# A change to a kernel

A Trainium2 kernel in raw Bass. Each change is traced through the code before it is run; then its result is given, and at the end why.

## The inputs

From the reference program:

~~~python
kernel_name = 'mk_xattn_ffn_d1_seqx_r8_ee8f6a'
~~~

The reference program's inputs, by name, type and shape:

~~~text
x: float32 [4, 256, 128]
ctx_1024: float32 [4, 256, 128]
L0_xattn_Wq: float32 [128, 128]
L0_xattn_bq: float32 [128]
L0_xattn_Wk: float32 [128, 128]
L0_xattn_bk: float32 [128]
L0_xattn_Wv: float32 [128, 128]
L0_xattn_bv: float32 [128]
L0_xattn_Er: float32 [256, 8]
L0_ffn_gate: float32 [128, 8]
L0_ffn_W1: float32 [8, 128, 256]
L0_ffn_b1: float32 [8, 256]
L0_ffn_W2: float32 [8, 256, 128]
L0_ffn_b2: float32 [8, 128]
~~~

## The kernel

This version passes the check below. Parts that the changes do not touch are left out, as marked.

~~~python
from contextlib import ExitStack
import numpy as np
from concourse import mybir
F32 = mybir.dt.float32
BF16 = mybir.dt.bfloat16
ALU = mybir.AluOpType
ACT = mybir.ActivationFunctionType
AX = mybir.AxisListType
B, S, D, H, DH = 4, 256, 128, 16, 8
E, HID = 8, 256
P = 128
TILES = B * S // P
ROWS = 8
GROUPS = 4
BLOCK = ROWS * GROUPS
BLOCKS = B * S // BLOCK
PER_BATCH = S // BLOCK
PER_TILE = P // BLOCK
CHUNKS = 2 * E
HALF = H // 2
HP = HALF * DH
MASK_W = GROUPS * BLOCK
MASKED = -1e30
EPS = 1e-5
SCALE = float(DH) ** -0.5
TIE = 1.2e-38
HT_BUFS = 3
PARTS_FROM = 3
def shape_constants():
    part = np.arange(P)
    row_mask = (part[:, None] % ROWS == np.arange(ROWS)).astype(np.float32)
    head_mask = (part[:, None] // DH == np.arange(H)).astype(np.float32)
    mask_rows = (np.arange(ROWS)[:, None] == np.tile(np.arange(ROWS), HALF)).astype(np.float32)
    row = ROWS * np.arange(GROUPS)[None, :, None] + np.arange(ROWS)[:, None, None]
    after = np.where(np.arange(BLOCK)[None, None, :] > row, MASKED, 0.0).astype(np.float32)
    mask = np.concatenate([mask_rows, after.reshape(ROWS, GROUPS * BLOCK)], axis=1)
    i, j = np.meshgrid(np.arange(E), np.arange(E), indexing="ij")
    tie = np.broadcast_to(np.where(j < i, TIE, 0.0).astype(np.float32).reshape(1, E * E), (P, E * E))
    wide = np.concatenate([np.eye(P, dtype=np.float32), row_mask, head_mask, tie], axis=1)
    return {"const_wide": np.ascontiguousarray(wide), "const_mask": mask}
def window(k, g):
    return GROUPS * BLOCK * k * (k + 1) // 2 + g * BLOCK * (k + 1)
WINDOWS = window(PER_BATCH, 0)
def er_windows(er):
    padded = [np.pad(er.T, ((0, 0), (r, BLOCK - r))) for r in range(ROWS)]
    shifted = np.concatenate(padded)
    cuts = []
    for k in range(PER_BATCH):
        for g in range(GROUPS):
            row0 = BLOCK * k + ROWS * g
            cuts.append(shifted[:, S - 1 - row0:S - 1 - row0 + BLOCK * (k + 1)])
    return np.ascontiguousarray(np.concatenate(cuts, axis=1))
ORDER = [(b, k) for b in range(B) for k in range(PER_BATCH)]
TILE_OF = [2 * b + k // PER_TILE for b, k in ORDER]
FIRST_BLOCK = [TILE_OF.index(u) for u in range(TILES)]
LAST_BLOCK = [max(n for n in range(BLOCKS) if TILE_OF[n] == u) for u in range(TILES)]
JOBS = [[2 * b, 2 * b + 1] for b in range(B)]
def units_of(n):
    keys = BLOCK * (ORDER[n][1] + 1)
    return [(c, c * P, min(P, keys - c * P)) for c in range((keys + P - 1) // P)]
def together(n):
    return {0: 4, 1: 2}.get(ORDER[n][1], 1)
def pitch(n):
    return BLOCK * (ORDER[n][1] + 1) if together(n) > 1 else S
LAG = 1
FFN_AFTER = [8 * b + 12 + 2 * LAG for b in range(B - 2)]
IN_PARTS = [k >= PARTS_FROM for _, k in ORDER]
def parts_count(n):
    return sum(IN_PARTS[:n + 1])
TURN_AT = {n: [] for n in range(BLOCKS)}
TURN_IN_FFN = {n: [] for n in FFN_AFTER + [BLOCKS - 1]}
for _n in range(BLOCKS):
    _in = [f for f in TURN_IN_FFN if _n <= f < _n + LAG]
    (TURN_IN_FFN[_in[0]] if _in else TURN_AT[_n + LAG]).append(_n)
UNITS_BEFORE = [0]
for _n in range(BLOCKS):
    UNITS_BEFORE.append(UNITS_BEFORE[-1] + len(units_of(_n)))
def by_act(n, c):
    return c == 1 or (n >= PER_BATCH and ORDER[n][1] == PER_BATCH - 1)
BY_ACT = [by_act(_n, c) for _n in range(BLOCKS) for c, _, _ in units_of(_n)]
def copies_count(unit, by_act):
    return sum(who == by_act for who in BY_ACT[:unit + 1])
KV, LN_T, Q, Q_T, ROWS_0, ROWS_1, ROWS_2, ROWS_3 = range(8)
VALUES_T, LN2_T, GATE = range(3)
VW = 32
WARM = (6, 2, 0, 2, 2, 0, 4, 4)
ER_CHUNKS = ((0, 1), (1, 2), (2, 3), (3, 5), (5, PER_BATCH))
PREP_AT = [[(n // PER_BATCH + 1, n % PER_BATCH)] if n // PER_BATCH + 1 < B else [] for n in range(BLOCKS)]
VALUES_AT = {LAST_BLOCK[_u] + 2 - _u % 2 + LAG: _u for _u in range(TILES - 1)}
TILE_AT = [[] for n in range(BLOCKS)]
for _j in range(B):
    TILE_AT[LAST_BLOCK[2 * _j] + 3 + LAG].append((_j, VALUES_T, 2 * _j))
for _j in range(B - 1):
    for _i, _job_step in ((0, (_j, VALUES_T, 2 * _j + 1)), (2, (_j, LN2_T, None)), (3, (_j, GATE, None))):
        TILE_AT[LAST_BLOCK[2 * _j + 1] + 2 + LAG + _i].append(_job_step)
def done_count(b, step):
    return 8 * b + 1 + (step if b or step >= ROWS_0 else (LN_T, Q, Q_T, KV).index(step))
def copied_count(b, step):
    return done_count(b, step) - 4 * b
def tile_count(j, step, u=None):
    before = sum(len(tiles) + 2 for tiles in JOBS[:j])
    return before + (JOBS[j].index(u) + 1 if step == VALUES_T else len(JOBS[j]) + step)
def build(nc, t):
    ctx = ExitStack()
    with ctx:
        def sb(name, shape, dt=F32):
            return ctx.enter_context(nc.sbuf_tensor(name, shape, dt))
        def ps(name, shape, dt=F32):
            return ctx.enter_context(nc.psum_tensor(name, shape, dt))
        def sem(name):
            return ctx.enter_context(nc.semaphore(name))
# ... lines 112 to 119 left out
        windows = sb("windows", [P, 2, WINDOWS])
        mask_sb = sb("mask_sb", [ROWS, HP + MASK_W])
        mask_bf = sb("mask_bf", [P, HP + MASK_W], BF16)
        wide = sb("wide", [P, P + ROWS + H + E * E])
        ident = wide[:, 0:P]
        row_mask = wide[:, P:P + ROWS]
        head_mask = wide[:, P + ROWS:P + ROWS + H]
        tie_tri = wide[:, P + ROWS + H:].rearrange("p (i j) -> p i j", i=E)
        w1 = sb("w1", [D, E, HID])
        w2 = sb("w2", [P, CHUNKS, D])
        b1_col = sb("b1_col", [P, CHUNKS])
        b2_all = sb("b2_all", [P, E, D])
        gate_sb = sb("gate_sb", [D, E])
        stats = sb("stats", [P, TILES, 6])
        mean_var = sb("mean_var", [P, TILES, 2])
        var_eps = sb("var_eps", [P, TILES])
        rstd = sb("rstd", [P, TILES])
        minus_half = sb("minus_half", [P, TILES])
        centre = sb("centre", [D, D])
        wqc = sb("wqc", [D, D])
        xT = sb("xT", [D, S])
        kT = sb("kT", [D, B, S])
        v_one = sb("v_one", [P, TILES, H, VW])
        q_sb = sb("q_sb", [P, 2, D])
        qT = sb("qT", [D, 2, P])
        q_expand = sb("q_expand", [P, 2, HALF, 2, ROWS * DH])
        q_mix = sb("q_mix", [P, 2, 2, 2, P // ROWS, HALF, ROWS])
        neg_max = sb("neg_max", [P, 4, GROUPS])
        probs = sb("probs", [P, 3, GROUPS * S])
        probsT = sb("probsT", [P, 3, H, P])
        inv_sum = sb("inv_sum", [P, H])
        pv_sb = sb("pv_sb", [P, 2, H // 4, P])
        attn = sb("attn", [P, H, DH])
        x1 = sb("x1", [P, TILES, D])
        stats2 = sb("stats2", [P, 2, 6])
        mean_var2 = sb("mean_var2", [P, 2, 2])
        var_eps2 = sb("var_eps2", [P, 2])
        rstd2 = sb("rstd2", [P, 2])
        xn2 = sb("xn2", [P, 2, D])
        xn2T = sb("xn2T", [D, TILES, P])
        logits = sb("logits", [P, 2, E])
        sorted8 = sb("sorted8", [P, 2, E])
# ... lines 162 to 180 left out
        def h_ps(b, i):
            return sc[b < len(FFN_AFTER)][:, 2 * i:2 * i + 2, :]
        def o_ps(b, i):
            return sc[b >= len(FFN_AFTER)][:, 2 * i, :].rearrange("p (s d) -> p s d", d=D)
        k0_ps = sc[1][:, 0, :]
        def prep_bank(b, step):
            if b:
                return prep_ps
            return {KV: tile_ps, LN_T: prep_ps, Q: pt[0], Q_T: pt[1],
                    ROWS_0: sc[1][:, 0:2, :].rearrange("p g n -> p (g n)"),
                    ROWS_1: sc[1][:, 2:4, :].rearrange("p g n -> p (g n)"),
                    ROWS_2: tile_ps, ROWS_3: pt[1]}[step]
        def turned_operands(n, c):
            k = ORDER[n][1]
            q0 = BLOCK * (k % PER_TILE)
            keys = units_of(n)[c][2]
            bank = pt[(UNITS_BEFORE[n] + c) % 2]
            m = together(n)
            out = probsT[0:keys, k // PER_TILE + c, :, q0:q0 + BLOCK].rearrange("p h (g r) -> p g h r", r=ROWS)
            return [(out[:, j::m, :, :],
                     bank[j * keys:(j + 1) * keys, 0:GROUPS // m * P].rearrange("p (g h r) -> p g h r", h=H, r=ROWS))
                    for j in range(m)]
        def expand_operands(s, half):
            shape = [P, HALF, ROWS, DH]
            q = q_sb[:, s, half * HP:(half + 1) * HP].rearrange("p (h d) -> p h d", d=DH)
            return (q_expand[:, s, :, 1 - half, :].rearrange("p h (r d) -> p h r d", r=ROWS),
                    q.unsqueeze(2).to_broadcast(shape), row_mask.unsqueeze(1).unsqueeze(3).to_broadcast(shape))
        def heads_operands(b, s, half, g0, g1):
            rows = slice(HP * half, HP * (half + 1))
            shape = [HP, g1 - g0, HALF, ROWS]
            q = qT[rows, s, ROWS * g0:ROWS * g1].rearrange("p (g r) -> p g r", r=ROWS)
            mask = head_mask[rows, HALF * half:HALF * (half + 1)]
            return (q_mix[rows, b % 2, s, half, g0:g1, :, :], q.unsqueeze(2).to_broadcast(shape),
                    mask.unsqueeze(1).unsqueeze(3).to_broadcast(shape))
        def rows_operands(b, i, half):
            rows = slice(HP * (1 - half), HP * (2 - half))
            src = prep_bank(b, ROWS_0 + i)[rows, :].rearrange("p (h g r) -> p g h r", h=4, r=ROWS)
            h0 = 4 * (i % 2)
            return q_mix[rows, b % 2, i // 2, half, :, h0:h0 + 4, :], src
        def spread_operands(b, k, half):
            keys = BLOCK * (k + 1)
            rows = slice(HP * half, HP * (half + 1))
            out = windows[rows, half, window(k, 0):window(k + 1, 0)].rearrange("p (g n) -> p g n", g=GROUPS)
            return out, kT[rows, b, 0:keys].unsqueeze(1).to_broadcast([HP, GROUPS, keys])
        x_loaded = sem("x_loaded")
        rest_loaded = sem("rest_loaded")
        const_loaded = sem("const_loaded")
        er_loaded = {k0: sem(f"er_loaded_{k0}") for k0, _ in ER_CHUNKS}
        mask_loaded = sem("mask_loaded")
        wqkv_loaded = sem("wqkv_loaded")
        ctx_loaded = sem("ctx_loaded")
        bias_loaded = sem("bias_loaded")
        ffn_loaded = sem("ffn_loaded")
        stored = sem("stored")
# ... lines 235 to 243 left out
        probs_zeroed = sem("probs_zeroed")
        prep_done = sem("prep_done")
        prep_copied = sem("prep_copied")
        rows_copied = sem("rows_copied")
        expanded0 = sem("expanded0")
        expanded = sem("expanded")
        mask_zeroed = sem("mask_zeroed")
        mask_ready = sem("mask_ready")
        first_spread = sem("first_spread")
        spread = [sem(f"spread_{k}") for k in range(PER_BATCH)]
        k0_copied = sem("k0_copied")
        half2_copied = sem("half2_copied")
        heads0_ready = sem("heads0_ready")
        first_half_ready = sem("first_half_ready")
        heads_ready = sem("heads_ready")
        first_scored = sem("first_scored")
        first_max_ready = sem("first_max_ready")
        scores_done = sem("scores_done")
        max_ready = sem("max_ready")
        exp_done = sem("exp_done")
        turned = sem("turned")
        turned_copied = sem("turned_copied")
        act_copied = sem("act_copied")
        pv_done = sem("pv_done")
        pv_copied = sem("pv_copied")
        pv_used = sem("pv_used")
        var2_ready = sem("var2_ready")
        rstd2_ready = sem("rstd2_ready")
        xn2_ready = sem("xn2_ready")
        tile_done = sem("tile_done")
        tile_copied = sem("tile_copied")
# ... lines 275 to 281 left out
        dve_chain = sem("dve_chain")
        block = ctx.enter_context(nc.Block())
        @block.sync
        def _(sp):
            x_in = t["x"].rearrange("b (s p) d -> p (b s) d", p=P)
            out = t["out"].rearrange("b (s p) d -> p (b s) d", p=P)
            sp.dma_start(x_sb[:, 0:2, :], x_in[:, 0:2, :]).then_inc(x_loaded, 16)
            sp.dma_start(wqkv[:, :], t["wqkv"]).then_inc(wqkv_loaded, 16)
            def er_load(k0, k1):
                c0, c1 = window(k0, 0), window(k1, 0)
                sp.dma_start(windows[HP:P, 0, c0:c1], t["er"][:, c0:c1]).then_inc(er_loaded[k0], 16)
                sp.dma_start(windows[0:HP, 1, c0:c1], t["er"][:, c0:c1]).then_inc(er_loaded[k0], 16)
            def spread_keys(b, k):
                for half in range(2):
                    sp.dma_start(*spread_operands(b, k, half)).then_inc(spread[k], 16)
            def store(b):
                sp.wait_ge(added, E * (b + 1))
                sp.dma_start(out[:, 2 * b:2 * b + 2, :], x1[:, 2 * b:2 * b + 2, :]).then_inc(stored, 16)
            for k0, k1 in ER_CHUNKS[:3]:
                er_load(k0, k1)
            sp.dma_start(x_sb[:, 2:TILES, :], x_in[:, 2:TILES, :]).then_inc(rest_loaded, 16)
            sp.wait_ge(k0_copied, 1)
            spread_keys(0, 1)
            spread_keys(0, 2)
            er_load(*ER_CHUNKS[3])
            spread_keys(0, 3)
            spread_keys(0, 4)
            er_load(*ER_CHUNKS[4])
            for k in range(5, PER_BATCH):
                spread_keys(0, k)
            for n in range(BLOCKS - PER_BATCH):
                b, k = ORDER[n + PER_BATCH]
                sp.wait_ge(scores_done, n + 1)
                if n % PER_BATCH == 0:
                    sp.wait_ge(prep_copied, copied_count(b, KV))
                spread_keys(b, k)
                if n == 1:
                    sp.dma_start(w1[:, :, :], t["w1"].rearrange("e d h -> d e h")).then_inc(ffn_loaded, 16)
                if n == 3:
                    sp.dma_start(w2[:, :, :], t["w2"].rearrange("e (c p) d -> p (e c) d", p=P)
                                 ).then_inc(ffn_loaded, 16)
                if n == 5:
                    sp.dma_start(b1_col[:, :], t["b1T"]).then_inc(ffn_loaded, 16)
                    sp.dma_start(gate_sb[:, :], t["gate"]).then_inc(ffn_loaded, 16)
                    sp.dma_start(b2_all[:, :, :].rearrange("p e d -> p (e d)"), t["b2"].partition_broadcast(P)
                                 ).then_inc(ffn_loaded, 16)
                if n - 1 in FFN_AFTER:
                    store(FFN_AFTER.index(n - 1))
            for b in range(sum(at + 1 < BLOCKS - PER_BATCH for at in FFN_AFTER), B):
                store(b)
            sp.wait_ge(stored, 16 * B)
        @block.gpsimd
        def _(pool):
            pool.memset(zeros[:, :], 0.0).then_inc(zeroed, 1)
            pool.memset(mask_bf[:, :], 0.0).then_inc(mask_zeroed, 1)
            pool.memset(minus_half[:, :], -0.5).then_inc(filled, 1)
            pool.memset(v_one[:, :, :, DH:DH + 1], 1.0).then_inc(filled, 1)
            pool.memset(v_one[:, :, :, DH + 1:VW], 0.0).then_inc(filled, 1)
            pool.wait_ge(filled, 3)
            pool.wait_ge(var_ready, 1)
            pool.tensor_tensor(rstd[:, 0:2], var_eps[:, 0:2], minus_half[:, 0:2], ALU.pow).then_inc(rstd_ready, 1)
            def expand(u):
                s = u % 2
                if s == 0 or u == 1:
                    pool.wait_ge(prep_copied, copied_count(u // 2, Q))
                if u >= 2:
                    pool.wait_ge(prep_done, 8 * (u // 2 - 1) + (ROWS_1 if s == 0 else ROWS_3) + 1)
                for half in range(2):
                    last = pool.tensor_tensor(*expand_operands(s, half), ALU.mult)
                last.then_inc(expanded, 1)
            def heads(b, s):
                pool.wait_ge(prep_copied, copied_count(b, Q_T))
                tiles = 2 * b + s
                pool.tensor_tensor(*heads_operands(b, s, 0, 0, P // ROWS), ALU.mult).then_inc(first_half_ready, 1)
                pool.wait_ge(first_half_ready, tiles)
                pool.tensor_tensor(*heads_operands(b, s, 1, 0, P // ROWS), ALU.mult).then_inc(heads_ready, 1)
                pool.wait_ge(heads_ready, tiles)
            def power(j):
                pool.wait_ge(var2_ready, j + 1)
                w = len(JOBS[j])
                pool.tensor_tensor(rstd2[:, 0:w], var_eps2[:, 0:w], minus_half[:, 0:w], ALU.pow
                                   ).then_inc(rstd2_ready, 1)
            pool.wait_ge(const_loaded, 16)
            pool.wait_ge(heads0_ready, 1)
            expand(1)
            heads(0, 1)
            for i, (u0, u1) in enumerate(((2, 4), (4, TILES))):
                pool.wait_ge(var_ready, i + 2)
                pool.tensor_tensor(rstd[:, u0:u1], var_eps[:, u0:u1], minus_half[:, u0:u1], ALU.pow
                                   ).then_inc(rstd_ready, 1)
            for b in range(1, B):
                if b >= 2:
                    power(b - 2)
                expand(2 * b)
                heads(b, 0)
                expand(2 * b + 1)
                heads(b, 1)
            power(B - 2)
            power(B - 1)
        @block.tensor
        def _(pe):
            def prep(b, step):
                out_ps = prep_bank(b, step)
                if step == KV:
                    pe.wait_ge(ctx_loaded, 16)
                    pe.wait_ge(wqkv_loaded, 16)
                    if b > 1:
                        pe.wait_ge(rows_copied, 4 * b)
                    if b > 0:
                        pe.wait_ge(rest_loaded, 32)
                    if b > 0:
                        pe.matmul(out_ps[:, 0:S], wkT[:, :], ctxT[:, b * S:(b + 1) * S], start=True, stop=True)
                    for s in range(2):
                        out = out_ps[:, S + s * P:S + (s + 1) * P]
                        mm = pe.matmul(out, ctxT[:, b * S + s * P:b * S + (s + 1) * P], wvT[:, :],
                                       start=True, stop=True)
                elif step == LN_T:
                    if b > 0:
                        pe.wait_ge(prep_copied, copied_count(b, KV))
                        pe.wait_ge(rest_loaded, 32)
                    else:
                        pe.wait_ge(const_loaded, 16)
                        pe.wait_ge(x_loaded, 16)
                    for s in range(2):
                        mm = pe.transpose(out_ps[:, s * P:(s + 1) * P], x_sb[:, 2 * b + s, :], ident)
                elif step == Q:
                    pe.wait_ge(prep_copied, copied_count(b, LN_T))
                    if b == 0:
                        pe.wait_ge(wq_centred, 1)
                    for s in range(2):
                        out = out_ps[:, s * P:(s + 1) * P]
                        mm = pe.matmul(out, xT[:, s * P:(s + 1) * P], wqc[:, :], start=True, stop=True)
                elif step == Q_T:
                    pe.wait_ge(prep_copied, copied_count(b, Q))
                    for s in range(2):
                        mm = pe.transpose(out_ps[:, s * P:(s + 1) * P], q_sb[:, s, :], ident)
                else:
                    i = step - ROWS_0
                    s = i // 2
                    if b > 0 and i > 0:
                        pe.wait_ge(rows_copied, 4 * b + i)
                    elif b > 0:
                        pe.wait_ge(prep_copied, copied_count(b, Q_T))
                    elif i > 1:
                        pe.wait_ge(prep_copied, copied_count(0, KV))
                    if b == 0 and s == 0:
                        pe.wait_ge(k0_copied, 1)
# ... lines 429 to 432 left out
                        pair = q_expand[:, s, 4 * (i % 2) + j, :, :].rearrange("p a c -> p (a c)")
                        mm = pe.transpose(out_ps[:, j * P:(j + 1) * P], pair, ident)
                mm.then_inc(prep_done, 1)
            def scores(n):
                b, k = ORDER[n]
                s = k // PER_TILE
                if n == FIRST_BLOCK[2 * b + s]:
                    pe.wait_ge(rows_copied, 4 * b + 2 * s + 2)
                    if b:
                        pe.wait_ge(prep_copied, copied_count(b, KV))
                    else:
                        pe.wait_ge(k0_copied, 1)
                    if n == 0:
                        pe.wait_ge(half2_copied, 1)
                        pe.wait_ge(heads0_ready, 1)
                    else:
                        pe.wait_ge(heads_ready, 2 * b + s)
                if n == 0:
                    pe.wait_ge(mask_ready, 1)
                    pe.wait_ge(first_spread, 1)
                elif n == 1:
                    pe.wait_ge(heads0_ready, 2)
                elif n == FIRST_BLOCK[1]:
                    pe.wait_ge(half2_copied, 3)
                if b == 0 and k in er_loaded:
                    pe.wait_ge(er_loaded[k], 32)
                if n:
                    pe.wait_ge(spread[k], 32 * (b if k == ORDER[0][1] else b + 1))
                if n >= 2:
                    pe.wait_ge(exp_done, n - 1)
                if n - 1 in FFN_AFTER:
                    pe.wait_ge(relu_done, E * (FFN_AFTER.index(n - 1) + 1))
                if n - 2 in FFN_AFTER:
                    pe.wait_ge(added, E * (FFN_AFTER.index(n - 2) + 1))
                keys = BLOCK * (k + 1)
                for g in range(GROUPS):
                    row0 = BLOCK * k + ROWS * g
                    group = (row0 - P * s) // ROWS
                    for half in range(2):
                        pe.matmul(sc[n % 2][HP * half:HP * (half + 1), g, 0:keys],
                                  q_mix[:, b % 2, s, half, group, :, :].rearrange("p h r -> p (h r)"),
                                  windows[:, half, window(k, g):window(k, g) + keys],
                                  start=(g % 2 == 0), stop=False, tile_position=(0, HP * half),
                                  skip_group_check=True)
                    if g % 2 == 0:
                        continue
                    for half in range(2):
                        masks = mask_bf[:, HP + BLOCK * (g - 1):HP + BLOCK * (g + 1)]
                        mm = pe.matmul(sc[n % 2][HP * half:HP * (half + 1), g - 1:g + 1, keys - BLOCK:keys],
                                       mask_bf[:, 0:HP], masks.rearrange("p (g c) -> p g c", g=2),
                                       start=False, stop=True, tile_position=(0, HP * half), skip_group_check=True)
                    if IN_PARTS[n] and g == 1:
                        mm.then_inc(first_scored, 1)
                mm.then_inc(scores_done, 1)
            def turn(n):
                pe.wait_ge(exp_done, n + 1)
                for c, key0, keys in units_of(n):
                    unit = UNITS_BEFORE[n] + c
                    if unit >= 2 and BY_ACT[unit - 2]:
                        pe.wait_ge(act_copied, copies_count(unit - 2, True))
                    elif unit >= 2:
                        pe.wait_ge(turned_copied, copies_count(unit - 2, False))
                    elif unit == 1:
                        pe.wait_ge(rows_copied, 4)
                        pe.wait_ge(half2_copied, 3)
# ... lines 498 to 503 left out
            def values(u):
# ... lines 505 to 509 left out
                if u == 0:
                    pe.wait_ge(filled, 3)
                elif s == 0:
                    pe.wait_ge(tile_copied, 2 * b)
                else:
                    pe.wait_ge(pv_used, u)
                pe.wait_ge(prep_copied, copied_count(b, KV))
                for m in range(H // 4):
                    for c in range(s + 1):
# ... lines 519 to 523 left out
            def tile(j, step, u):
                last = JOBS[j][-1]
                if step == VALUES_T:
                    pe.wait_ge(pv_copied, u + 1)
                    for m in range(H // 4):
                        mm = pe.transpose(tile_ps[:, P * m:P * (m + 1)], pv_sb[:, u % 2, m, :], ident)
                elif step == LN2_T:
                    pe.wait_ge(pv_used, last + 1)
                    pe.wait_ge(xn2_ready, j + 1)
                    for i in range(len(JOBS[j])):
                        mm = pe.transpose(tile_ps[:, P * i:P * (i + 1)], xn2[:, i, :], ident)
                elif step == GATE:
                    pe.wait_ge(tile_copied, 2 * j + 1)
                    pe.wait_ge(ffn_loaded, 80)
# ... lines 538 to 541 left out
            def hidden(b, e):
                i = E * b + e
                if e == 0:
                    pe.wait_ge(tile_copied, 2 * b + 1)
                    pe.wait_ge(exp_done, FFN_AFTER[b] if b < len(FFN_AFTER) else BLOCKS - 1)
                if i >= 2:
                    pe.wait_ge(relu_done, i - 1)
                tok = xn2T[:, 2 * b:2 * b + 2, :].rearrange("p t n -> p (t n)")
                for c in range(2):
                    mm = pe.matmul(h_ps(b, i % 2)[:, c, :], w1[:, e, P * c:P * (c + 1)], tok, start=True, stop=True)
                mm.then_inc(h_done, 1)
            def expert(b, e):
                i = E * b + e
                pe.wait_ge(relu_done, i + 1)
                if e == 0:
                    pe.wait_ge(exp_done, min(FFN_AFTER[b] + 1 if b < len(FFN_AFTER) else BLOCKS, BLOCKS))
                if i >= 2:
                    pe.wait_ge(added, i - 1)
                for s in range(2):
                    for c in range(2):
                        mm = pe.matmul(o_ps(b, i % 2)[:, s, :], hT[:, i % HT_BUFS, c, s * P:(s + 1) * P],
                                       w2[:, 2 * e + c, :], start=(c == 0), stop=(c == 1))
                mm.then_inc(expert_done, 1)
            def ffn(b, n):
                hidden(b, 0)
                hidden(b, 1)
                for m in TURN_IN_FFN[n]:
                    turn(m)
                expert(b, 0)
                for e in range(1, E):
                    if e + 1 < E:
                        hidden(b, e + 1)
                    expert(b, e)
            def keep_clock(count, bank=sc[0]):
                for _ in range(count):
                    pe.matmul(bank[:, 0:2, :].rearrange("p g n -> p (g n)"), zeros[:, 0:P], zeros[:, P:],
                              start=True, stop=True)
# ... lines 579 to 637 left out
        def _(act):
# ... lines 639 to 644 left out
            def rows_out(b, i):
                act.wait_ge(prep_done, done_count(b, ROWS_0 + i))
                out, src = rows_operands(b, i, 0)
                last = act.activation(out, src, ACT.Copy)
                if b or i == 0:
                    out, src = rows_operands(b, i, 1)
                    last = act.activation(out, src, ACT.Copy)
                last.then_inc(rows_copied, 1)
            def act_out(n):
                for c, _, _ in units_of(n):
                    if by_act(n, c):
                        u = TILE_OF[n]
                        act.wait_ge(turned, UNITS_BEFORE[n] + c + 1)
                        if u >= 2 and n == FIRST_BLOCK[u]:
                            act.wait_ge(pv_done, u - 1)
                        if n == FIRST_BLOCK[1]:
                            act.wait_ge(probs_zeroed, 2)
                        (out, src), = turned_operands(n, c)
                        act.activation(out, src, ACT.Copy).then_inc(act_copied, 1)
            def exponents(n):
                if IN_PARTS[n]:
# ... lines 666 to 682 left out
            def values_out(u):
                act.wait_ge(pv_done, u + 1)
                act.activation(pv_sb[:, u % 2, :, :].rearrange("p m n -> p (m n)"), tile_ps[:, :], ACT.Copy
                               ).then_inc(pv_copied, 1)
            def gate_exponents(j):
                act.wait_ge(top_ready, j + 1)
                for i in range(len(JOBS[j])):
                    last = act.activation(gate_exp[:, i, :], logits[:, i, :], ACT.Exp, bias=neg_top[:, i:i + 1],
                                          accum_out=gate_sum[:, i:i + 1])
                last.then_inc(gate_exp_ready, 1)
            def relu(b, e):
                i = E * b + e
                act.wait_ge(h_done, i + 1)
                if i >= HT_BUFS:
                    act.wait_ge(expert_done, i - HT_BUFS + 1)
                if i == 0:
                    act.wait_ge(ffn_loaded, 80)
                for c in range(2):
                    last = act.activation(hT[:, i % HT_BUFS, c, :], h_ps(b, i % 2)[:, c, :], ACT.Relu,
                                          bias=b1_col[:, 2 * e + c:2 * e + c + 1])
                last.then_inc(relu_done, 1)
# ... lines 704 to 711 left out
            act.wait_ge(zeroed, 1)
            nothing = zeros[:, 0:1].to_broadcast([P, H * P])
            act.activation(probsT[:, 0, :, :].rearrange("p h q -> p (h q)"), nothing, ACT.Copy
                           ).then_inc(probs_zeroed, 1)
            rows_out(0, 0)
            rows_out(0, 1)
            for n in range(BLOCKS):
# ... lines 719 to 728 left out
                for b, step in PREP_AT[n]:
                    if step >= ROWS_0:
                        rows_out(b, step - ROWS_0)
                for j, step, u in TILE_AT[n]:
                    if step == GATE:
# ... lines 734 to 752 left out
        def _(dve):
            chain = [0]
            def link(ins):
                chain[0] += 1
                ins.then_inc(dve_chain, 1)
                dve.wait_ge(dve_chain, chain[0])
            def prep_out(b, step):
                dve.wait_ge(prep_done, done_count(b, step))
                src = prep_bank(b, step)
                if step == LN_T:
                    dve.tensor_copy(xT[:, :], src[:, 0:S]).then_inc(prep_copied, 1)
                elif step == KV:
                    if b:
                        dve.tensor_scalar(kT[:, b, :], src[:, 0:S], bk_col, None, ALU.add)
                    bv = bv_all.rearrange("p (h d) -> p h d", h=H).unsqueeze(1).to_broadcast([P, 2, H, DH])
                    dve.tensor_tensor(v_one[:, 2 * b:2 * b + 2, :, 0:DH],
                                      src[:, S:2 * S].rearrange("p (s h d) -> p s h d", s=2, h=H),
                                      bv, ALU.add).then_inc(prep_copied, 1)
                elif step == Q:
                    dve.wait_ge(rstd_ready, min(b, 2) + 1)
                    for half in range(2):
                        u = 2 * b + half
                        last = dve.scalar_tensor_tensor(out=q_sb[:, half, :], in0=src[:, half * P:(half + 1) * P],
                                                        scalar=rstd[:, u:u + 1], in1=bq_scaled[:, :],
                                                        op0=ALU.mult, op1=ALU.add)
                    last.then_inc(prep_copied, 1)
                elif step == Q_T:
                    if b:
                        dve.wait_ge(heads_ready, 2 * b - 1)
                    dve.tensor_copy(qT[:, :, :].rearrange("p s n -> p (s n)"), src[:, 0:S]
                                    ).then_inc(prep_copied, 1)
            def expand0():
                dve.wait_ge(prep_copied, copied_count(0, Q))
                for half in range(2):
                    last = dve.tensor_tensor(*expand_operands(0, half), ALU.mult)
                last.then_inc(expanded0, 1)
            def second_half_rows(i):
                dve.wait_ge(prep_done, done_count(0, ROWS_0 + i))
                dve.tensor_copy(*rows_operands(0, i, 1)).then_inc(half2_copied, 1)
            def heads0(g0, g1):
                dve.wait_ge(prep_copied, copied_count(0, Q_T))
                for half in range(2):
                    last = dve.tensor_tensor(*heads_operands(0, 0, half, g0, g1), ALU.mult)
                last.then_inc(heads0_ready, 1)
            def maxima(n):
                keys = BLOCK * (ORDER[n][1] + 1)
                g0 = 0
                if IN_PARTS[n]:
                    dve.wait_ge(first_scored, parts_count(n))
                    dve.tensor_reduce(neg_max[:, n % 4, 0:2], sc[n % 2][:, 0:2, 0:keys], AX.X, ALU.max,
                                      negate=True).then_inc(first_max_ready, 1)
                    g0 = 2
                for j, step, u in TILE_AT[n]:
                    if step == LN2_T:
                        norm2(j)
                dve.wait_ge(scores_done, n + 1)
                dve.tensor_reduce(neg_max[:, n % 4, g0:], sc[n % 2][:, g0:, 0:keys], AX.X, ALU.max,
                                  negate=True).then_inc(max_ready, 1)
            def turned_out(n):
                if by_act(n, 0):
                    return
                u = TILE_OF[n]
                dve.wait_ge(turned, UNITS_BEFORE[n] + 1)
                if u >= 2 and n == FIRST_BLOCK[u]:
                    dve.wait_ge(pv_done, u - 1)
                if n == 0:
                    dve.wait_ge(probs_zeroed, 1)
                for out, src in turned_operands(n, 0):
                    last = dve.tensor_copy(out, src)
                last.then_inc(turned_copied, 1)
            def residual(j, u):
                i = JOBS[j].index(u)
                pv = tile_ps[:, :].rearrange("p (h c) -> p h c", h=H)
                link(dve.reciprocal(inv_sum[:, :], pv[:, :, DH]))
                dve.tensor_tensor(attn[:, :, :], pv[:, :, 0:DH],
                                  inv_sum[:, :].unsqueeze(2).to_broadcast([P, H, DH]), ALU.mult).then_inc(pv_used, 1)
                dve.wait_ge(pv_used, u + 1)
                link(dve.tensor_tensor(x1[:, u, :], attn[:, :, :].rearrange("p h d -> p (h d)"), x_sb[:, u, :],
# ... lines 831 to 836 left out
            def norm2(j):
                dve.wait_ge(rstd2_ready, j + 1)
                if j:
                    dve.wait_ge(tile_done, tile_count(j - 1, LN2_T))
                for i, u in enumerate(JOBS[j]):
                    last = dve.tensor_scalar(xn2[:, i, :], x1[:, u, :], mean_var2[:, i, 0:1], rstd2[:, i:i + 1],
                                             ALU.subtract, ALU.mult)
                last.then_inc(xn2_ready, 1)
            def tile_out(j, step, u):
                dve.wait_ge(tile_done, tile_count(j, step, u))
                u0, w = JOBS[j][0], len(JOBS[j])
                if step == VALUES_T:
                    residual(j, u)
                elif step == LN2_T:
                    dve.tensor_copy(xn2T[:, u0:u0 + w, :].rearrange("p t n -> p (t n)"), tile_ps[:, 0:w * P]
                                    ).then_inc(tile_copied, 1)
                elif step == GATE:
                    dve.tensor_copy(logits[:, 0:w, :].rearrange("p t e -> p (t e)"), tile_ps[:, 0:w * E]
                                    ).then_inc(tile_copied, 1)
# ... lines 856 to 858 left out
                    link(last)
                    dve.tensor_scalar(neg_top[:, 0:w], sorted8[:, 0:w, 0], -1.0, None, ALU.mult
                                      ).then_inc(top_ready, 1)
            def pick(j):
                u0, w = JOBS[j][0], len(JOBS[j])
                square = [P, w, E, E]
                link(dve.tensor_tensor(diff[:, 0:w], logits[:, 0:w, :].unsqueeze(2).to_broadcast(square),
                                       logits[:, 0:w, :].unsqueeze(3).to_broadcast(square), ALU.subtract))
                link(dve.scalar_tensor_tensor(out=above[:, 0:w], in0=diff[:, 0:w], scalar=-1.0,
                                              in1=tie_tri.unsqueeze(1).to_broadcast(square),
                                              op0=ALU.mult, op1=ALU.is_lt))
                link(dve.tensor_reduce(rank[:, 0:w, :], above[:, 0:w], AX.X, ALU.add))
                dve.wait_ge(gate_exp_ready, j + 1)
                for i in range(w):
                    dve.scalar_tensor_tensor(out=picked[:, i, :], in0=rank[:, i, :], scalar=2.0,
                                             in1=gate_exp[:, i, :], op0=ALU.is_lt, op1=ALU.mult,
                                             accum_out=picked_sum[:, i:i + 1])
                link(dve.reciprocal(inv_gate_sum[:, 0:w], gate_sum[:, 0:w]))
                link(dve.tensor_tensor(denom[:, 0:w], picked_sum[:, 0:w], inv_gate_sum[:, 0:w], ALU.mult))
                link(dve.tensor_scalar(guarded[:, 0:w], denom[:, 0:w], 1e-12, None, ALU.max))
                link(dve.reciprocal(inv_denom[:, 0:w], guarded[:, 0:w]))
                for i in range(w):
                    last = dve.tensor_scalar(gates[:, u0 + i, :], picked[:, i, :], inv_gate_sum[:, i:i + 1],
                                             inv_denom[:, i:i + 1], ALU.mult, ALU.mult)
                last.then_inc(gates_ready, 1)
            def add_expert(b, e):
# ... lines 885 to 887 left out
                else:
                    dve.wait_ge(added, i)
                tiles = (2 * b, 2 * b + 1)
                for u in tiles:
                    last = dve.scalar_tensor_tensor(out=x1[:, u, :], in0=b2_all[:, e, :],
                                                    scalar=gates[:, u, e:e + 1], in1=x1[:, u, :],
                                                    op0=ALU.mult, op1=ALU.add)
                link(last)
                dve.wait_ge(expert_done, i + 1)
# ... lines 897 to 901 left out
            def variances(u0, u1):
                for u in range(u0, u1):
                    ins = dve.bn_stats(stats[:, u, :], x_sb[:, u, :])
                link(ins)
                for u in range(u0, u1):
                    ins = dve.bn_aggr(mean_var[:, u, :], stats[:, u, :])
                link(ins)
                dve.tensor_scalar(var_eps[:, u0:u1], mean_var[:, u0:u1, 1], EPS, float(DH), ALU.add, ALU.mult
                                  ).then_inc(var_ready, 1)
# ... lines 911 to 915 left out
            dve.wait_ge(bias_loaded, 16)
            dve.tensor_scalar(bq_scaled[:, :], bq_all, SCALE, None, ALU.mult).then_inc(bq_ready, 1)
            dve.wait_ge(bq_ready, 1)
            prep_out(0, Q)
# ... lines 920 to 923 left out
            dve.wait_ge(mask_zeroed, 1)
            dve.tensor_copy(mask_bf[0:ROWS, :], mask_sb[:, :]).then_inc(mask_ready, 1)
            second_half_rows(1)
            dve.wait_ge(k0_copied, 1)
# ... lines 928 to 973 left out
def kernel(x, ctx_1024, L0_xattn_Wq, L0_xattn_bq, L0_xattn_Wk, L0_xattn_bk, L0_xattn_Wv, L0_xattn_bv,
# ... lines 975 to 993 left out
    t = {k: nc.dram_tensor("in_" + k, v.shape, mybir.dt.from_np(v.dtype), kind="ExternalInput").ap()
         for k, v in arrays.items()}
    t["out"] = nc.dram_tensor("out", (B, S, D), F32, kind="ExternalOutput").ap()
# ... lines 997 to 1000 left out
~~~

## The check

Each version is built for the chip and then run in the instruction-level simulator with its race detector on. The run must end, and the outputs must be finite and agree with the reference within bounds. A version can fail by a data race, a semaphore race, a deadlock, NaN or inf, wrong values, a read of memory that it has not written, or a refusal by the build. The simulator fills memory that was never written with NaN and refuses most reads of bytes that still belong to an earlier tile. The race detector takes semaphore waits and drains, with what follows from them, as order. Queue order serves between TensorE's matmuls and transposes, except in the row-tile case below; on another engine it does not order a compute instruction's write after an earlier compute instruction's read, whatever the distance. It also counts as data races, when nothing orders them, two engines on one PSUM bank and 32-partition quadrant, reads included; two matmuls from different row tiles of one tiling mode into one bank and quadrant; and two Pool instructions in which different Q7 cores both read or both write the same 16 partitions, the cores being counted from each operand's start partition. A wait on an engine's compute instruction covers its earlier compute instructions. Most reads of SBUF or PSUM bytes last written under another tensor's name are refused, padding included.

## Change 1, to the kernel above

~~~diff
--- before.py
+++ after.py
@@ -81,6 +81,7 @@
 def copies_count(unit, by_act):
     return sum(who == by_act for who in BY_ACT[:unit + 1])
 KV, LN_T, Q, Q_T, ROWS_0, ROWS_1, ROWS_2, ROWS_3 = range(8)
+DIAGONAL_AT = Q_T
 VALUES_T, LN2_T, GATE = range(3)
 VW = 32
 WARM = (6, 2, 0, 2, 2, 0, 4, 4)
@@ -143,7 +144,7 @@
         q_sb = sb("q_sb", [P, 2, D])
         qT = sb("qT", [D, 2, P])
         q_expand = sb("q_expand", [P, 2, HALF, 2, ROWS * DH])
-        q_mix = sb("q_mix", [P, 2, 2, 2, P // ROWS, HALF, ROWS])
+        q_mix = sb("q_mix", [P, 2, 2, 2, HALF, P])
         neg_max = sb("neg_max", [P, 4, GROUPS])
         probs = sb("probs", [P, 3, GROUPS * S])
         probsT = sb("probsT", [P, 3, H, P])
@@ -207,16 +208,16 @@
                     q.unsqueeze(2).to_broadcast(shape), row_mask.unsqueeze(1).unsqueeze(3).to_broadcast(shape))
         def heads_operands(b, s, half, g0, g1):
             rows = slice(HP * half, HP * (half + 1))
-            shape = [HP, g1 - g0, HALF, ROWS]
-            q = qT[rows, s, ROWS * g0:ROWS * g1].rearrange("p (g r) -> p g r", r=ROWS)
+            shape = [HP, HALF, ROWS * (g1 - g0)]
             mask = head_mask[rows, HALF * half:HALF * (half + 1)]
-            return (q_mix[rows, b % 2, s, half, g0:g1, :, :], q.unsqueeze(2).to_broadcast(shape),
-                    mask.unsqueeze(1).unsqueeze(3).to_broadcast(shape))
+            return (q_mix[rows, b % 2, s, half, :, ROWS * g0:ROWS * g1],
+                    qT[rows, s, ROWS * g0:ROWS * g1].unsqueeze(1).to_broadcast(shape),
+                    mask.unsqueeze(2).to_broadcast(shape))
         def rows_operands(b, i, half):
             rows = slice(HP * (1 - half), HP * (2 - half))
-            src = prep_bank(b, ROWS_0 + i)[rows, :].rearrange("p (h g r) -> p g h r", h=4, r=ROWS)
+            src = prep_bank(b, ROWS_0 + i)[rows, :].rearrange("p (h t) -> p h t", h=4)
             h0 = 4 * (i % 2)
-            return q_mix[rows, b % 2, i // 2, half, :, h0:h0 + 4, :], src
+            return q_mix[rows, b % 2, i // 2, half, h0:h0 + 4, :], src
         def spread_operands(b, k, half):
             keys = BLOCK * (k + 1)
             rows = slice(HP * half, HP * (half + 1))
@@ -256,6 +257,8 @@
         heads0_ready = sem("heads0_ready")
         first_half_ready = sem("first_half_ready")
         heads_ready = sem("heads_ready")
+        diagonal_zeroed = sem("diagonal_zeroed")
+        diagonal_loaded = sem("diagonal_loaded")
         first_scored = sem("first_scored")
         first_max_ready = sem("first_max_ready")
         scores_done = sem("scores_done")
@@ -294,6 +297,14 @@
             def spread_keys(b, k):
                 for half in range(2):
                     sp.dma_start(*spread_operands(b, k, half)).then_inc(spread[k], 16)
+            def diagonal(b):
+                sp.wait_ge(prep_copied, copied_count(b, Q_T))
+                if b == 1:
+                    sp.wait_ge(diagonal_zeroed, 2)
+                for h in range(H):
+                    rows = slice(DH * h, DH * (h + 1))
+                    sp.dma_start(q_mix[rows, b % 2, :, h // HALF, h % HALF, :], qT[rows, :, :]
+                                 ).then_inc(diagonal_loaded, 16)
             def store(b):
                 sp.wait_ge(added, E * (b + 1))
                 sp.dma_start(out[:, 2 * b:2 * b + 2, :], x1[:, 2 * b:2 * b + 2, :]).then_inc(stored, 16)
@@ -315,6 +326,8 @@
                 if n % PER_BATCH == 0:
                     sp.wait_ge(prep_copied, copied_count(b, KV))
                 spread_keys(b, k)
+                if k == DIAGONAL_AT:
+                    diagonal(b)
                 if n == 1:
                     sp.dma_start(w1[:, :, :], t["w1"].rearrange("e d h -> d e h")).then_inc(ffn_loaded, 16)
                 if n == 3:
@@ -349,13 +362,12 @@
                 for half in range(2):
                     last = pool.tensor_tensor(*expand_operands(s, half), ALU.mult)
                 last.then_inc(expanded, 1)
-            def heads(b, s):
-                pool.wait_ge(prep_copied, copied_count(b, Q_T))
-                tiles = 2 * b + s
-                pool.tensor_tensor(*heads_operands(b, s, 0, 0, P // ROWS), ALU.mult).then_inc(first_half_ready, 1)
-                pool.wait_ge(first_half_ready, tiles)
-                pool.tensor_tensor(*heads_operands(b, s, 1, 0, P // ROWS), ALU.mult).then_inc(heads_ready, 1)
-                pool.wait_ge(heads_ready, tiles)
+            def heads1():
+                pool.wait_ge(prep_copied, copied_count(0, Q_T))
+                pool.tensor_tensor(*heads_operands(0, 1, 0, 0, P // ROWS), ALU.mult).then_inc(first_half_ready, 1)
+                pool.wait_ge(first_half_ready, 1)
+                pool.tensor_tensor(*heads_operands(0, 1, 1, 0, P // ROWS), ALU.mult).then_inc(heads_ready, 1)
+                pool.wait_ge(heads_ready, 1)
             def power(j):
                 pool.wait_ge(var2_ready, j + 1)
                 w = len(JOBS[j])
@@ -364,7 +376,10 @@
             pool.wait_ge(const_loaded, 16)
             pool.wait_ge(heads0_ready, 1)
             expand(1)
-            heads(0, 1)
+            heads1()
+            for half in range(2):
+                rows = slice(HP * half, HP * (half + 1))
+                pool.memset(q_mix[rows, 1, :, half, :, :], 0.0).then_inc(diagonal_zeroed, 1)
             for i, (u0, u1) in enumerate(((2, 4), (4, TILES))):
                 pool.wait_ge(var_ready, i + 2)
                 pool.tensor_tensor(rstd[:, u0:u1], var_eps[:, u0:u1], minus_half[:, u0:u1], ALU.pow
@@ -373,9 +388,7 @@
                 if b >= 2:
                     power(b - 2)
                 expand(2 * b)
-                heads(b, 0)
                 expand(2 * b + 1)
-                heads(b, 1)
             power(B - 2)
             power(B - 1)
         @block.tensor
@@ -445,8 +458,10 @@
                     if n == 0:
                         pe.wait_ge(half2_copied, 1)
                         pe.wait_ge(heads0_ready, 1)
+                    elif b == 0:
+                        pe.wait_ge(heads_ready, 1)
                     else:
-                        pe.wait_ge(heads_ready, 2 * b + s)
+                        pe.wait_ge(diagonal_loaded, 16 * H * b)
                 if n == 0:
                     pe.wait_ge(mask_ready, 1)
                     pe.wait_ge(first_spread, 1)
@@ -470,7 +485,7 @@
                     group = (row0 - P * s) // ROWS
                     for half in range(2):
                         pe.matmul(sc[n % 2][HP * half:HP * (half + 1), g, 0:keys],
-                                  q_mix[:, b % 2, s, half, group, :, :].rearrange("p h r -> p (h r)"),
+                                  q_mix[:, b % 2, s, half, :, ROWS * group:ROWS * (group + 1)],
                                   windows[:, half, window(k, g):window(k, g) + keys],
                                   start=(g % 2 == 0), stop=False, tile_position=(0, HP * half),
                                   skip_group_check=True)
@@ -777,8 +792,10 @@
                                                         op0=ALU.mult, op1=ALU.add)
                     last.then_inc(prep_copied, 1)
                 elif step == Q_T:
-                    if b:
-                        dve.wait_ge(heads_ready, 2 * b - 1)
+                    if b == 1:
+                        dve.wait_ge(heads_ready, 1)
+                    elif b:
+                        dve.wait_ge(diagonal_loaded, 16 * H * (b - 1))
                     dve.tensor_copy(qT[:, :, :].rearrange("p s n -> p (s n)"), src[:, 0:S]
                                     ).then_inc(prep_copied, 1)
             def expand0():
~~~

### Trace

1. The diff, hunk by hunk.
 - `DIAGONAL_AT = Q_T`, which is 3.
 - `q_mix` goes from `[P, 2, 2, 2, 16, 8, 8]` to `[P, 2, 2, 2, 8, 128]`.
 - `heads_operands` and `rows_operands` are rewritten for the new layout.
 - New semaphores `diagonal_zeroed` and `diagonal_loaded`.
 - SP gains `diagonal(b)`: 16 DMAs from `qT` into `q_mix`, called at `k == DIAGONAL_AT`.
 - Pool: `heads(b, s)` becomes `heads1()`; two memsets of `q_mix[rows, 1, ...]` are added; the heads calls for b >= 1 are removed.
 - PE: `scores` waits on `diagonal_loaded` for b >= 1, and the stationary operand is sliced as `[:, ROWS*group:ROWS*(group+1)]`.
 - DVE: Q_T waits on `heads_ready` 1 for b = 1 and on `diagonal_loaded` after that.

2. Layout. The old free size is 2·2·2·16·8·8 = 8192 elements; the new one is 2·2·2·8·128 = 8192. Space is unchanged. The token index t = 8·group + r and the head index h have swapped nesting. `rows_operands` reads a 512-column bank as `"p (h t) -> p h t"` with h=4, t=128, and writes `[64, 4, 128]` at `h0:h0+4`. The old pattern placed the same source (h, g, r) at (g, h, r), so the mapping agrees. The matmul slice gives 8 heads by 8 rows in order h then r, 64 columns as before, now with a head step of 128 elements. Partition starts are 0 or 64 on both sides.

3. Are the products of `heads_operands` right? The output is `[64, 8, 8*(g1-g0)]`, q is broadcast over heads with `unsqueeze(1)`, and the mask `[64, 8]` is broadcast over tokens with `unsqueeze(2)`. For head h only partitions with part // 8 = h survive. This matches the old values.

4. Does the DMA version build the same matrix? For h = 0 it copies `qT[0:8, :, :]` to `q_mix[0:8, b%2, :, 0, 0, :]`; for h = 9, `qT[72:80]` to half 1, head 1. Both sides are `[8, 2, 128]`, so the shapes agree. Everything off the diagonal must be zero already. For buffer 1 the Pool memsets supply it, and `sp.wait_ge(diagonal_zeroed, 2)` orders the first DMA after both. For buffer 0 at b = 2 the zeros are left from batch 0's masked products by `heads0` and `heads1`. ACT's `rows_out` writes rows `HP*(1-half)` of each half, the complementary partitions, so it neither destroys the zeros nor meets the DMAs. Values hold.

5. Reuse of `q_mix`. `diagonal(2)` runs at n = 11 (ORDER[19] is k = 3), behind `sp.wait_ge(scores_done, 12)`. Batch 0's last scores are block 7, count 8, so its readers are finished. `diagonal(3)` at n = 19 waits for 20, and batch 1 ends at 16. Closed by that wait.

6. Reuse of `qT`. The DVE copy for b = 1 waits on `heads_ready` 1, Pool's last read. For b = 2 it waits on 16·16·1 = 256, the full count of batch 1's 16 DMAs; for b = 3, on 512. No partial count is used.

7. Can increments of a later batch meet those waits early? PE at block 8 needs 256; batch 2's DMAs are issued only after `scores_done` 12, which PE reaches after passing that wait. The second wait on 256 at block 12 repeats a value PE has already seen. DVE's wait on 256 comes before its Q_T copy of batch 2, and `diagonal(2)` waits for that copy: `copied_count(2, Q_T)` = 8·2+1+3−8 = 12. The semaphore side is sound.

8. Does SP's new wait close a cycle? At n = 3 SP waits for `prep_copied` 8, and Q_T of batch 1 is scheduled at block 3 by `PREP_AT`. It needs `rstd_ready` 2 from Pool, which follows the memsets; those need `heads1`, hence batch 0's Q_T. Scores of blocks 4 to 7 use keys already spread before the loop. Nothing there needs SP beyond this point, so no deadlock shows in the printed lines.

9. Removed Pool waits. `expand(2 * b)` still waits for Q; `expand(2 * b + 1)` relies on that same wait, and Q copies both halves under one increment. `q_expand` reuse is held by `prep_done`. The two consecutive expands are full 128-partition instructions, with the same core on the same partitions.

10. The neighbours of the new memsets on Pool. The check counts cores from each operand's start partition. In `heads1`, half 1 starts at partition 64 with 64 partitions, so cores 0–3 write 64–127. `pool.wait_ge(first_half_ready, 1)` orders it after `expand(1)`, whose cores 4–7 handle those partitions, and `pool.wait_ge(heads_ready, 1)` orders it before what follows.
 - The first memset, rows 0–63, uses cores 0–3 on their own partitions.
 - The second, `rows` = 64–127, uses cores 0–3 on partitions 64–127. It sits behind the `heads_ready` wait, and the two memsets share no partition.

11. What follows the second memset? The next Pool lines are `pool.wait_ge(var_ready, i + 2)` and `pool.tensor_tensor(rstd[:, u0:u1], ...)`. The pow writes `rstd` on all 128 partitions: core 4 writes 64–79, core 5 writes 80–95, and so on. The memset wrote partitions 64–79 with core 0 and 80–95 with core 1. Different cores both write the same 16 partitions. Is there order between them? The Trainium skill's GPSIMD page says consecutive Pool instructions are not a barrier between the Q7 cores and that a wait on the producer's completion semaphore is needed before an instruction that reads partitions a different core wrote. Pool never waits on `diagonal_zeroed`; its only waiter is SP.

12. Could `var_ready` 2 carry the order indirectly? DVE would have to learn of `diagonal_zeroed` through SP. SP reads it only inside `diagonal(1)`, after `prep_copied` 8. That copy needs batch 1's Q, which has `dve.wait_ge(rstd_ready, min(b, 2) + 1)` = 2, which is this very pow. Knowledge of the memset therefore cannot precede the pow. The pair is unordered on every schedule.

13. Is a byte overlap required? The check's rule names the 16 partitions, not bytes. The old `heads` fits: its wait on `first_half_ready` separates half 1 from `expand`, although these write `q_mix` and `q_expand` and read different tensors.

14. Weighing. Layout, DMA ordering, counts and liveness hold. The 3-D stationary slice is the only build question, and no printed line speaks against it. The certain fault is the second memset against the first `rstd` pow that follows it: cores 0–3 against cores 4–7 on partitions 64–127, with no Pool wait between that covers the memset. The forecast is a data race reported on Pool.

Verdict before the run: it fails with a data race (chance of passing: 8 in 100).

### Result

The version was refused by the build.

~~~text
AssertionError: matmul: the stationary operand (lhsT) lowers to [[8192, 128], [128, 8], [1, 8]], which must be a [K, M] pattern with exactly one free dimension (got 3 dims including the partition dim); slice or rearrange lhsT so its free dims merge (the compiler back end: "RHS AP can only have one free dimension")
  line 1014, in kernel: build(nc, t)
  line 394, in build: @block.tensor
  line 607, in _: scores(n)
  line 487, in scores: pe.matmul(sc[n % 2][HP * half:HP * (half + 1), g, 0:keys],
~~~

## Trying a fix

The build message says that `lhsT` lowers to `[[8192, 128], [128, 8], [1, 8]]` where one free dimension is required. Change 1 made `q_mix` `[P, 2, 2, 2, HALF, P]`, so the slice `ROWS * group:ROWS * (group + 1)` takes 8 rows at step 1 from each of 8 heads at step 128. 8 rows span 8 elements, not 128, so the two dims cannot merge. Step 2 saw the head step and step 14 let it pass. A repair must put the 64 columns of a group at one common step and let the DMAs fill that layout. Group, head, row order does so; moving the half outside the tile keeps each DMA destination at three dims, since the groups of both tiles then share step 64. Step 11 also names an unordered pair behind the build error: the second memset and the `rstd` pow. Pool needs a wait on `diagonal_zeroed`.

~~~diff
--- before.py
+++ after.py
@@ -145,5 +145,5 @@
         qT = sb("qT", [D, 2, P])
         q_expand = sb("q_expand", [P, 2, HALF, 2, ROWS * DH])
-        q_mix = sb("q_mix", [P, 2, 2, 2, HALF, P])
+        q_mix = sb("q_mix", [P, 2, 2, 2 * P // ROWS, HALF, ROWS])
         neg_max = sb("neg_max", [P, 4, GROUPS])
         probs = sb("probs", [P, 3, GROUPS * S])
@@ -209,14 +209,16 @@
         def heads_operands(b, s, half, g0, g1):
             rows = slice(HP * half, HP * (half + 1))
-            shape = [HP, HALF, ROWS * (g1 - g0)]
+            shape = [HP, g1 - g0, HALF, ROWS]
+            t0 = P // ROWS * s
+            q = qT[rows, s, ROWS * g0:ROWS * g1].rearrange("p (g r) -> p g r", r=ROWS)
             mask = head_mask[rows, HALF * half:HALF * (half + 1)]
-            return (q_mix[rows, b % 2, s, half, :, ROWS * g0:ROWS * g1],
-                    qT[rows, s, ROWS * g0:ROWS * g1].unsqueeze(1).to_broadcast(shape),
-                    mask.unsqueeze(2).to_broadcast(shape))
+            return (q_mix[rows, b % 2, half, t0 + g0:t0 + g1, :, :], q.unsqueeze(2).to_broadcast(shape),
+                    mask.unsqueeze(1).unsqueeze(3).to_broadcast(shape))
         def rows_operands(b, i, half):
             rows = slice(HP * (1 - half), HP * (2 - half))
-            src = prep_bank(b, ROWS_0 + i)[rows, :].rearrange("p (h t) -> p h t", h=4)
+            src = prep_bank(b, ROWS_0 + i)[rows, :].rearrange("p (h g r) -> p g h r", h=4, r=ROWS)
+            t0 = P // ROWS * (i // 2)
             h0 = 4 * (i % 2)
-            return q_mix[rows, b % 2, i // 2, half, h0:h0 + 4, :], src
+            return q_mix[rows, b % 2, half, t0:t0 + P // ROWS, h0:h0 + 4, :], src
         def spread_operands(b, k, half):
             keys = BLOCK * (k + 1)
@@ -304,5 +306,6 @@
                 for h in range(H):
                     rows = slice(DH * h, DH * (h + 1))
-                    sp.dma_start(q_mix[rows, b % 2, :, h // HALF, h % HALF, :], qT[rows, :, :]
+                    sp.dma_start(q_mix[rows, b % 2, h // HALF, :, h % HALF, :],
+                                 qT[rows, :, :].rearrange("p s (g r) -> p (s g) r", r=ROWS)
                                  ).then_inc(diagonal_loaded, 16)
             def store(b):
@@ -380,5 +383,6 @@
             for half in range(2):
                 rows = slice(HP * half, HP * (half + 1))
-                pool.memset(q_mix[rows, 1, :, half, :, :], 0.0).then_inc(diagonal_zeroed, 1)
+                pool.memset(q_mix[rows, 1, half, :, :, :], 0.0).then_inc(diagonal_zeroed, 1)
+            pool.wait_ge(diagonal_zeroed, 2)
             for i, (u0, u1) in enumerate(((2, 4), (4, TILES))):
                 pool.wait_ge(var_ready, i + 2)
@@ -486,5 +490,5 @@
                     for half in range(2):
                         pe.matmul(sc[n % 2][HP * half:HP * (half + 1), g, 0:keys],
-                                  q_mix[:, b % 2, s, half, :, ROWS * group:ROWS * (group + 1)],
+                                  q_mix[:, b % 2, half, P // ROWS * s + group, :, :].rearrange("p h r -> p (h r)"),
                                   windows[:, half, window(k, g):window(k, g) + keys],
                                   start=(g % 2 == 0), stop=False, tile_position=(0, HP * half),
~~~

The stationary operand becomes 64 adjacent elements, so the one-free-dimension rule is met. `q_mix` still holds 8192 elements per partition, and the 16 DMAs per batch and their counts stay. Both DMA sides are now `[8, 32, 8]` with short runs of 8 elements. The Pool wait covers both memsets, which depend on nothing later, so it adds no cycle. The remaining risk is an order lost with the removed Pool waits, resting partly on unprinted lines. Chance of passing: 80 in 100.

The patched version passed the check.

The pass confirms that the merged 64-column operand builds and that the DMA fill gives right values; nothing was run on a chip. The patch cures the fault and keeps the 16 DMAs per batch. It gives up the destination runs of 128 elements, now 8, and any overlap of the second memset with the first `rstd` pow after it. No run tested the `diagonal_zeroed` wait alone, so its need rests on the check's rule and the code, not on a run.

## Why change 1 failed

The rule comes from the message: the stationary operand must be a pattern with exactly one free dimension. Two free dimensions such as these, of 8 heads and 8 rows, merge only where the outer step equals the inner count times the inner step. Before the change the layout `P // ROWS, HALF, ROWS` with `group` fixed gave steps 8 and 1 with 8 rows, so `.rearrange("p h r -> p (h r)")` made one run of 64.

The trace in hindsight. Step 2 stopped short. It computed the deciding numbers, "64 columns as before, now with a head step of 128 elements", and never asked whether steps 128 and 1 merge. Step 14 went wrong: it let the layout hold, closed the operand on "no printed line speaks against it", an absence of a rule, and forecast a race report where the build refused the slice. Step 13 also slips where it says that the old `heads` and `expand` read different tensors: `head_mask` and `row_mask` are both slices of `wide`, in different columns, and its point about bytes does not depend on that. The diff showed the hint: the rearrange that merged head and row was removed from the stationary operand.

The race forecast in steps 10 to 13 was not put to the test, since the failing version was never built. By the check's counting, the second memset (start partition 64) and the following `pow` on 128 partitions do use different cores on partitions 64–127, and step 11's count of cores holds. The patched version has a Pool wait for `diagonal_zeroed` 2 after both memsets, which orders the pair, so its pass neither shows nor rules out that this was a real second fault. A build refusal would in any case come first.

To carry over. When a change reorders a buffer that feeds a matmul's stationary operand, write out the slice's steps and counts and check that its free dimensions merge into one (outer step equal to inner count times inner step).
